# First raw-Bass version of the fused conditioned projection and top-2 mixture-of-experts FFN: subject projection, routing with on-chip slot tables, expert tiles, combine, RMS norm and residual

A Trainium2 kernel in raw Bass, reviewed for correctness before it was run.

## The reference

~~~python
import numpy as np
import jax
import jax.numpy as jnp
def _softmax(x, axis=-1):
    return jax.nn.softmax(x, axis=axis)
def _gelu(x):
    return jax.nn.gelu(x, approximate=True)
def _silu(x):
    return jax.nn.silu(x)
def _sigmoid(x):
    return jax.nn.sigmoid(x)
def _layernorm(x, axis=-1, eps=1e-05):
    m = jnp.mean(x, axis=axis, keepdims=True)
    v = jnp.var(x, axis=axis, keepdims=True)
    return (x - m) / jnp.sqrt(v + eps)
def _scatter_add(tgt, idx, src, axis=0):
    return tgt.at[idx].add(src)
def _segment_sum(src, seg, n):
    return jax.ops.segment_sum(src, seg, n)
kernel_name = 'mk_adaln_ffn_d1_seqx_r4_9cc64b'
def setup_inputs(seed: int=0):
    np.random.seed(seed)
    _w = jnp.asarray
    def _rec_inputs():
        import jax
        import jax.numpy as jnp
        _rk = jax.random.key(seed)
        x = -0.000125 + 0.9999 * jax.random.normal(jax.random.fold_in(_rk, 1), (64, 64, 512), jnp.float32)
        _lenS = 64 - jax.random.randint(jax.random.fold_in(_rk, 7), (64,), 0, max(1, 64 // 4) + 1, jnp.int32)
        _lenS2 = 64 - jax.random.randint(jax.random.fold_in(_rk, 8), (64,), 0, max(1, 64 // 4) + 1, jnp.int32)
        itok_B_0_7 = jax.random.randint(jax.random.fold_in(_rk, 11), (64,), 0, 8, jnp.int32)
        fside_8xS_0 = -0.00162727 + 0.0609077 * jax.random.normal(jax.random.fold_in(_rk, 12), (8, 64), jnp.float32)
        return (x, itok_B_0_7, fside_8xS_0)
    x, itok_B_0_7, fside_8xS_0 = _rec_inputs()
    def _L0_cond_setup():
        import jax, jax.numpy as jnp
        import numpy as np
        B, C, T = (64, 64, 512)
        D, N = (64, 8)
        key = jax.random.key(seed)
        k_x, k_s, k_w, k_b = jax.random.split(key, 4)
        scale = 1.0 / np.sqrt(C)
        x = jax.random.normal(k_x, (B, C, T), dtype=jnp.float32)
        subjects = jax.random.randint(k_s, (B,), 0, N, dtype=jnp.int64)
        weights = jax.random.normal(k_w, (N, C, D), dtype=jnp.float32) * scale
        bias = jax.random.normal(k_b, (N, D), dtype=jnp.float32) * scale
        return {'x': x, 'subjects': subjects, 'weights': weights, 'bias': bias}
    _L0_cond_all = _L0_cond_setup()
    _L0_cond_in = {k: v for k, v in _L0_cond_all.items() if k in ('weights',)}
    del _L0_cond_all
    def _L0_ffn_setup():
        import jax, jax.numpy as jnp
        import numpy as np
        TOP_K = 2
        EPS = 1e-06
        key = jax.random.key(seed)
        ks = jax.random.split(key, 5)
        B, S, D, E = (4, 512, 512, 8)
        sd = 1.0 / np.sqrt(D)
        return {'x': jax.random.normal(ks[0], (B, S, D), jnp.float32), 'router_w': jax.random.normal(ks[1], (D, E), jnp.float32) * sd, 'router_b': jnp.zeros((E,), jnp.float32), 'expert_w': jax.random.normal(ks[2], (E, D, D), jnp.float32) * sd, 'expert_b': jnp.zeros((E, D), jnp.float32), 'proj_w': jax.random.normal(ks[3], (D, D), jnp.float32) * sd, 'proj_b': jnp.zeros((D,), jnp.float32), 'norm_w': jnp.ones((D,), jnp.float32)}
    _L0_ffn_all = _L0_ffn_setup()
    _L0_ffn_in = {k: v for k, v in _L0_ffn_all.items() if k in ('router_w', 'router_b', 'expert_w', 'expert_b', 'proj_w', 'proj_b', 'norm_w')}
    del _L0_ffn_all
    return {'x': x, 'itok_B_0_7': itok_B_0_7, 'fside_8xS_0': fside_8xS_0, 'L0_cond_weights': _L0_cond_in['weights'], 'L0_ffn_router_w': _L0_ffn_in['router_w'], 'L0_ffn_router_b': _L0_ffn_in['router_b'], 'L0_ffn_expert_w': _L0_ffn_in['expert_w'], 'L0_ffn_expert_b': _L0_ffn_in['expert_b'], 'L0_ffn_proj_w': _L0_ffn_in['proj_w'], 'L0_ffn_proj_b': _L0_ffn_in['proj_b'], 'L0_ffn_norm_w': _L0_ffn_in['norm_w']}
def reference(x, itok_B_0_7, fside_8xS_0, L0_cond_weights, L0_ffn_router_w, L0_ffn_router_b, L0_ffn_expert_w, L0_ffn_expert_b, L0_ffn_proj_w, L0_ffn_proj_b, L0_ffn_norm_w):
    import jax
    import jax.numpy as jnp
    def _L0_cond_ref(x, subjects, weights, bias):
        import jax, jax.numpy as jnp
        import numpy as np
        B, C, T = (64, 64, 512)
        D, N = (64, 8)
        w = weights[subjects]
        b = bias[subjects]
        out = jnp.einsum('bct,bcd->bdt', x, w)
        out = out + b[:, :, None]
        return out
    def _L0_ffn_ref(x, router_w, router_b, expert_w, expert_b, proj_w, proj_b, norm_w):
        import jax, jax.numpy as jnp
        import numpy as np
        TOP_K = 2
        EPS = 1e-06
        B, S, D = x.shape
        E = router_b.shape[0]
        logits = jnp.einsum('bsd,de->bse', x, router_w) + router_b
        topk_vals, topk_idx = jax.lax.top_k(logits, TOP_K)
        topk_w = jax.nn.softmax(topk_vals, axis=-1)
        full_w = jnp.sum(jax.nn.one_hot(topk_idx, E, dtype=x.dtype) * topk_w[..., None], axis=-2)
        xf = x.reshape(-1, D)
        h = jnp.einsum('td,edf->etf', xf, expert_w) + expert_b[:, None, :]
        expert_out = jax.nn.silu(h)
        combined = jnp.einsum('etf,te->tf', expert_out, full_w.reshape(-1, E)).reshape(B, S, D)
        out = jnp.einsum('bsd,df->bsf', combined, proj_w) + proj_b
        y = x + out
        rms = jnp.sqrt(jnp.mean(y * y, axis=-1, keepdims=True) + EPS)
        return norm_w * (y / rms)
    x = x + _L0_ffn_ref(_L0_cond_ref(x, itok_B_0_7, L0_cond_weights, fside_8xS_0), L0_ffn_router_w, L0_ffn_router_b, L0_ffn_expert_w, L0_ffn_expert_b, L0_ffn_proj_w, L0_ffn_proj_b, L0_ffn_norm_w)
    return x
_drawn_inputs = setup_inputs
def setup_inputs(seed=0):
    import zlib
    import numpy as np
    out = dict(_drawn_inputs(seed))
    spreads = {'L0_ffn_router_b': (0.0, 0.1),
     'L0_ffn_expert_b': (0.0, 0.1),
     'L0_ffn_proj_b': (0.0, 0.1),
     'L0_ffn_norm_w': (1.0, 0.2)}
    factors = {}
    for name, (base, spread) in spreads.items():
        noise = np.random.default_rng([zlib.crc32(name.encode()), seed]).standard_normal(out[name].shape)
        drawn = base * np.exp(spread * noise) if base else spread * noise
        out[name] = jnp.asarray(drawn.astype(out[name].dtype))
    for name, factor in factors.items():
        out[name] = (out[name] * factor).astype(out[name].dtype)
    return out
~~~

## The kernel

A first version; none has passed the check yet.

The kernel projects each sample with its subject's weights and routes the 4096 rows to two of eight experts. It ranks the rows per expert with matmuls and builds a slot-to-token table in PSUM, so that only 71 tiles of expert work run instead of 256. Rows are gathered by indirect DMA, multiplied by resident expert weights split into float32r high and low parts, passed through SiLU and stored. They are then gathered back per token for the gated sum, projection, RMS norm and residual. Five engine programs run rings of four slots under hand-written semaphores, and SBUF regions are reused between phases.

~~~python
from contextlib import ExitStack
import concourse.bass as bass
from concourse import mybir
F32 = mybir.dt.float32
F32R = mybir.dt.float32r
F16 = mybir.dt.float16
BF16 = mybir.dt.bfloat16
I32 = mybir.dt.int32
U32 = mybir.dt.uint32
ALU = mybir.AluOpType
ACT = mybir.ActivationFunctionType
AX = mybir.AxisListType
P = 128
TOP_K = 2
RING = 4
LOG_P = 7
EPS = 1e-6
def run_tiles(eng, n, body):
    for s in range(RING):
        body(s, s, 0)
    turns = (n - 1) // RING
    with eng.Fori(1, turns) as turn:
        for s in range(RING):
            body(turn * RING + s, s, turn)
    for t in range(turns * RING, n):
        body(t, t % RING, turns)
def from_tile(t, k):
    return not isinstance(t, int) or t >= k
def adaln_moe_ffn(nc, x, subject, side, cond_w, router_w, router_b, expert_w, expert_b, proj_w, proj_b, norm_w, out):
    B, C, T = x.shape
    E, _, D = cond_w.shape
    assert B * D % P == 0 and 2 * C == P and 2 * D == P and side.shape == (E, D)
    NT = B * D // P
    KC = T // P
    assert KC == RING and E == NT // RING == 8 and T == 512
    SLOT_TILES = TOP_K * NT + E - 1
    LOCAL = NT
    NC = E * LOCAL
    SHIFT_LOCAL = LOCAL.bit_length() - 1
    W_EXPERT = KC * T
    SHIFT_W, SHIFT_B = W_EXPERT.bit_length() - 1, T.bit_length() - 1
    MID = NT * P // 2
    x_rows = x.rearrange("b c t -> (b c) t")
    out_rows = out.rearrange("b c t -> (b c) t")
    w_rows = expert_w.rearrange("e k f -> (e k) f")
    z_dram = nc.dram_tensor("z_rows", [NT * P, T], F32).ap()
    y_dram = nc.dram_tensor("expert_rows", [SLOT_TILES * P, T], F32).ap()
    base = (nc.sbuf_base + 63) // 64 * 64
    top = [base]
    def sb(name, shape, dt, at=None):
        size = 1
        for n in shape[1:]:
            size *= n
        size *= {F32: 4, F32R: 4, I32: 4, U32: 4, F16: 2, BF16: 2}[dt]
        size = (size + 31) // 32 * 32
        where = top[0] if at is None else at[0]
        if at is None:
            top[0] += size
        else:
            at[0] += size
        return nc.alloc_sbuf_tensor_at(name, shape, dt, offset=where).ap()
    w_at = top[0]
    w_hi = sb("w_hi", [P, E * W_EXPERT], F32R)
    w_lo = sb("w_lo", [P, E * W_EXPERT], F32R)
    eb_all = sb("eb_all", [P, E * T], F32)
    rows = sb("rows", [P, 14, T], F32)
    X_RAW, Z_ROW, Z_T, W_RAW, Z_SLOT, Y_SLOT = 0, 4, 8, 10, 0, 4
    part_hi = sb("part_hi", [P, 2, T], F32R)
    part_lo = sb("part_lo", [P, 2, T], F32R)
    early_at = top[0]
    early = [early_at]
    cw_raw = sb("cw_raw", [P, E, D], F32, early)
    cw_parts = sb("cw_parts", [P, E, 2, D], F32R, early)
    bd = sb("bd", [P, RING, 2, P], F32R, early)
    oh_slot = sb("oh_slot", [P, RING * TOP_K, P], F16, early)
    oh_combo = sb("oh_combo", [P, RING * TOP_K, NC], F16, early)
    early_end = early[0]
    late = [early_at]
    p_hi = sb("p_hi", [P, KC * T], F32R, late)
    p_lo = sb("p_lo", [P, KC * T], F32R, late)
    top[0] = max(early_end, late[0])
    over = [w_at]
    ya = sb("ya", [P, RING, T], F32, over)
    yb = sb("yb", [P, RING, T], F32, over)
    comb = sb("comb", [P, 2, T], F32, over)
    z_res = sb("z_res", [P, RING, T], F32, over)
    x_res = sb("x_res", [P, RING, T], F32, over)
    yv = sb("yv", [P, 2, T], F32, over)
    o_row = sb("o_row", [P, RING, T], F32, over)
    junk = sb("junk", [P, T], F32, over)
    pb_all = sb("pb_all", [P, T], F32, over)
    nw_all = sb("nw_all", [P, T], F32, over)
    ident = sb("ident", [P, P], F32)
    tri = sb("tri", [P, P], BF16)
    ones = sb("ones", [P, P], BF16)
    iota_combo = sb("iota_combo", [P, NC], F16)
    zeros_16 = sb("zeros_16", [P, P], F16)
    iota_e = sb("iota_e", [P, E], F32)
    iota_t = sb("iota_t", [P, SLOT_TILES], F32)
    token = sb("token", [P, NT], F32)
    subj = sb("subj", [P, B], I32)
    subj_f = sb("subj_f", [P, B], F32)
    side_t = sb("side_t", [P, E], F32)
    bias_sel = sb("bias_sel", [P, NT, E], F32)
    bias = sb("bias", [P, NT], F32)
    rw = sb("rw", [P, KC, E], F32)
    rb = sb("rb", [P, E], F32)
    lg = sb("lg", [P, RING, E], F32)
    v8 = sb("v8", [P, RING, 8], F32)
    i8 = sb("i8", [P, RING, 8], U32)
    idx_f = sb("idx_f", [P, RING, TOP_K], F32)
    oh_all = sb("oh_all", [P, NT, TOP_K, E], BF16)
    chosen = sb("chosen", [P, 1 + RING, E], BF16)
    chosen_sum = sb("chosen_sum", [P, E], F32)
    rank_sel = sb("rank_sel", [P, RING, TOP_K, E], F32)
    rank_all = sb("rank_all", [P, NT, TOP_K], F32)
    rank_i = sb("rank_i", [P, RING, TOP_K], I32)
    slot_i = sb("slot_i", [P, RING, TOP_K], I32)
    local_i = sb("local_i", [P, RING, TOP_K], I32)
    slot_f = sb("slot_f", [P, RING, TOP_K], F32)
    combo_f = sb("combo_f", [P, RING, TOP_K], F32)
    gap = sb("gap", [P, NT], F32)
    gates = sb("gates", [P, NT, TOP_K], F32)
    gate_den = sb("gate_den", [P, NT], F32)
    token_of = sb("token_of", [P, NC], I32)
    cnt_i = sb("cnt_i", [P, E], I32)
    tiles_i = sb("tiles_i", [P, E], I32)
    tiles_f = sb("tiles_f", [P, E], F32)
    zeros = sb("zeros", [P, E], F32)
    tiles_incl = sb("tiles_incl", [P, E], F32)
    tiles_excl = sb("tiles_excl", [P, E], F32)
    step_e = sb("step_e", [P, E], F32)
    passed = rows[0:1, Z_T:Z_T + 2, :].rearrange("p s t -> p (s t)")[:, 0:SLOT_TILES * E].rearrange("p (t e) -> p t e", e=E)
    combo_row = sb("combo_row", [1, SLOT_TILES], F32)
    combo_i = sb("combo_i", [1, SLOT_TILES], I32)
    w_off = sb("w_off", [1, SLOT_TILES], I32)
    b_off = sb("b_off", [1, SLOT_TILES], I32)
    base_sel = rows[:, Z_T, :].rearrange("p (t k e) -> p t k e", k=TOP_K, e=E)
    base_row = sb("base_row", [P, NT, TOP_K], F32)
    slot_row = sb("slot_row", [P, NT, TOP_K], I32)
    idx_ring = sb("idx_ring", [P, RING], I32)
    idx2_ring = sb("idx2_ring", [P, RING, TOP_K], I32)
    eps_c = sb("eps_c", [P, 1], F32)
    ssq = sb("ssq", [P, RING], F32)
    rms = sb("rms", [P, RING], F32)
    rinv = sb("rinv", [P, RING], F32)
    assert top[0] <= nc.sbuf_top, (top[0], nc.sbuf_top)
    with ExitStack() as ctx:
        bank = [ctx.enter_context(nc.psum_tensor(f"bank{i}", [P, T], F32)) for i in range(8)]
        ps_z, ps_zt = bank[0:2], bank[2:4]
        ps_logit, ps_rank, ps_table, ps_count = bank[4:8]
        ps_gt, ps_h = bank[0:2], bank[2:4]
        ps_ct, ps_o = bank[4:6], bank[6:8]
        def sem(name):
            return ctx.enter_context(nc.semaphore(name))
        x_loaded = [sem(f"x_loaded{s}") for s in range(RING)]
        w_loaded = [sem(f"w_loaded{s}") for s in range(RING)]
        z_stored = [sem(f"z_stored{s}") for s in range(RING)]
        zg_loaded = [sem(f"zg_loaded{s}") for s in range(RING)]
        y_stored = [sem(f"y_stored{s}") for s in range(RING)]
        ya_loaded = [sem(f"ya_loaded{s}") for s in range(RING)]
        yb_loaded = [sem(f"yb_loaded{s}") for s in range(RING)]
        xz_loaded = [sem(f"xz_loaded{s}") for s in range(RING)]
        o_stored = [sem(f"o_stored{s}") for s in range(RING)]
        subj_loaded, small_loaded, cw_loaded, eb_loaded, pn_loaded = (
            sem(n) for n in ("subj_loaded", "small_loaded", "cw_loaded", "eb_loaded", "pn_loaded"))
        ident_zero, consts_ready, bd_zero, chain0 = (sem(n) for n in ("ident_zero", "consts_ready", "bd_zero", "chain0"))
        cw_hi_done, cw_ready, bias_ready = (sem(n) for n in ("cw_hi_done", "cw_ready", "bias_ready"))
        bd_ready, x_hi_done, x_split = sem("bd_ready"), sem("x_hi_done"), sem("x_split")
        z_mm, z_ready, zt_mm, zt_ready, logit_mm = (sem(n) for n in ("z_mm", "z_ready", "zt_mm", "zt_ready", "logit_mm"))
        w_hi_done, w_lo_done = sem("w_hi_done"), sem("w_lo_done")
        logit_copied, chosen_ready, rank_mm, rank_read = (
            sem(n) for n in ("logit_copied", "chosen_ready", "rank_mm", "rank_read"))
        onehot_ready, table_mm = sem("onehot_ready"), sem("table_mm")
        dve_step = sem("dve_step")
        onehot_step, tail_step = sem("onehot_step"), sem("tail_step")
        sum_ready, count_mm, table_read, tiles_known, rows_known = (
            sem(n) for n in ("sum_ready", "count_mm", "table_read", "tiles_known", "rows_known"))
        gate_exp, gates_ready = sem("gate_exp"), sem("gates_ready")
        p_hi_done, p_lo_done = sem("p_hi_done"), sem("p_lo_done")
        idx_ready, g_tr, g_hi_done, g_split, h_mm, h_read, y_ready = (
            sem(n) for n in ("idx_ready", "g_tr", "g_hi_done", "g_split", "h_mm", "h_read", "y_ready"))
        idx2_ready, ca_done, c_done, c_tr, c_hi_done, c_split, o_mm, u_done, yv_done, ssq_done, rms_done, rinv_done, n_done, o_done = (
            sem(n) for n in ("idx2_ready", "ca_done", "c_done", "c_tr", "c_hi_done", "c_split", "o_mm", "u_done",
                             "yv_done", "ssq_done", "rms_done", "rinv_done", "n_done", "o_done"))
        passed_pool, passed_dve = sem("passed_pool"), sem("passed_dve")
        block = ctx.enter_context(nc.Block())
        @block.sync
        def _(sp):
            for half in range(2):
                sp.dma_start(cw_raw[half * C:(half + 1) * C, :, :], cond_w.rearrange("e c d -> c e d")).then_inc(cw_loaded, 16)
            sp.dma_start(subj[:, :], subject.partition_broadcast(P)).then_inc(subj_loaded, 16)
            with nc.allow_non_contiguous_dma("8 x 64 side table, turned on its way in"):
                for half in range(2):
                    sp.dma_start(side_t[half * D:(half + 1) * D, :], side.rearrange("e d -> d e")).then_inc(small_loaded, 16)
            sp.dma_start(rw[:, :, :], router_w.rearrange("(c k) e -> k c e", k=P)).then_inc(small_loaded, 16)
            sp.dma_start(rb[:, :], router_b.partition_broadcast(P)).then_inc(small_loaded, 16)
            def store_z(t, s, turn):
                sp.wait_ge(z_ready, t + 1)
                sp.dma_start(z_dram[bass.ds(t * P, P), :], rows[:, Z_ROW + s, :]).then_inc(z_stored[s], 16)
            def routing(t, s, turn):
                if from_tile(t, RING):
                    sp.wait_ge(x_split, t - RING + 1)
                sp.dma_start(rows[:, X_RAW + s, :], x_rows[bass.ds(t * P, P), :]).then_inc(x_loaded[s], 16)
                if from_tile(t, RING):
                    sp.wait_ge(w_lo_done, t - RING + 1)
                sp.dma_start(rows[:, W_RAW + s, :], w_rows[bass.ds(t * P, P), :]).then_inc(w_loaded[s], 16)
                if from_tile(t, 3):
                    store_z(t - 3, (s + 1) % RING, None)
            run_tiles(sp, NT, routing)
            for t in range(NT - 3, NT):
                store_z(t, t % RING, None)
            for s in range(RING):
                sp.wait_ge(w_lo_done, NT - RING + s + 1)
                sp.dma_start(rows[:, W_RAW + s, :], proj_w[s * P:(s + 1) * P, :]).then_inc(w_loaded[s], 16)
            sp.dma_start(eb_all[:, :], expert_b.rearrange("e f -> (e f)").partition_broadcast(P)).then_inc(eb_loaded, 16)
            def store_y(t, s, turn):
                sp.wait_ge(y_ready, t + 1)
                sp.dma_start(y_dram[bass.ds(t * P, P), :], rows[:, Y_SLOT + s, :]).then_inc(y_stored[s], 16)
            run_tiles(sp, SLOT_TILES, store_y)
            sp.wait_ge(h_mm, SLOT_TILES)
            sp.dma_start(pb_all[:, :], proj_b.partition_broadcast(P)).then_inc(pn_loaded, 16)
            sp.dma_start(nw_all[:, :], norm_w.partition_broadcast(P)).then_inc(pn_loaded, 16)
            def store_o(t, s):
                sp.wait_ge(o_done, t + 1)
                sp.dma_start(out_rows[bass.ds(t * P, P), :], o_row[:, s, :]).then_inc(o_stored[s], 16)
            def output(t, s, turn):
                if from_tile(t, RING):
                    sp.wait_ge(yv_done, t - RING + 1)
                    sp.wait_ge(o_done, t - RING + 1)
                sp.dma_start(z_res[:, s, :], z_dram[bass.ds(t * P, P), :]).then_inc(xz_loaded[s], 16)
                sp.dma_start(x_res[:, s, :], x_rows[bass.ds(t * P, P), :]).then_inc(xz_loaded[s], 16)
                if from_tile(t, RING):
                    store_o(t - RING, s)
            run_tiles(sp, NT, output)
            for t in range(NT - RING, NT):
                store_o(t, t % RING)
            for s in range(RING):
                sp.wait_ge(o_stored[s], 16 * (NT // RING))
        @block.gpsimd
        def _(pool):
            g = nc.gpsimd
            def waited():
                pool.sem_inc(passed_pool, 1)
            g.memset(ident[:, :], 0.0).then_inc(ident_zero, 1)
            g.memset(tri[:, :], 1.0).then_inc(ident_zero, 1)
            g.memset(ones[:, :], 1.0).then_inc(consts_ready, 1)
            g.memset(eps_c[:, :], EPS).then_inc(consts_ready, 1)
            g.memset(zeros[:, :], 0.0).then_inc(consts_ready, 1)
            g.memset(chosen[:, 0, :], 0.0).then_inc(sum_ready, 1)
            g.memset(zeros_16[:, :], 0.0).then_inc(consts_ready, 1)
            g.iota(iota_combo[:, :], [[1, NC]], base=0, channel_multiplier=0,
                   allow_small_or_imprecise_dtypes=True).then_inc(consts_ready, 1)
            g.iota(iota_e[:, :], [[1, E]], base=0, channel_multiplier=0,
                   allow_small_or_imprecise_dtypes=True).then_inc(consts_ready, 1)
            g.iota(iota_t[:, :], [[1, SLOT_TILES]], base=0, channel_multiplier=0,
                   allow_small_or_imprecise_dtypes=True).then_inc(consts_ready, 1)
            g.iota(token[:, :], [[P, NT]], base=-MID, channel_multiplier=1,
                   allow_small_or_imprecise_dtypes=True).then_inc(consts_ready, 1)
            pool.wait_ge(ident_zero, 2)
            g.affine_select(out=ident[:, :], in_=ident[:, :], compare_op=ALU.not_equal, fill=1.0, base=0,
                            pattern=[[-1, P]], channel_multiplier=1).then_inc(consts_ready, 1)
            g.affine_select(out=tri[:, :], in_=tri[:, :], compare_op=ALU.is_gt, fill=0.0, base=0,
                            pattern=[[1, P]], channel_multiplier=-1).then_inc(consts_ready, 1)
            def w_lo_part(t, s):
                pool.wait_ge(w_hi_done, t + 1)
                flat = bass.ds(t * T, T)
                g.tensor_tensor(w_lo[:, flat], rows[:, W_RAW + s, :], w_hi[:, flat].bitcast(F32),
                                ALU.subtract).then_inc(w_lo_done, 1)
            def routing(t, s, turn):
                pool.wait_ge(x_loaded[s], 16 * (turn + 1))
                if from_tile(t, 2):
                    pool.wait_ge(z_mm, t - 1)
                waited()
                g.tensor_copy(part_hi[:, s % 2, :], rows[:, X_RAW + s, :]).then_inc(x_hi_done, 1)
                if from_tile(t, 2):
                    w_lo_part(t - 2, (s + 2) % RING)
            run_tiles(pool, NT, routing)
            for t in range(NT - 2, NT):
                w_lo_part(t, t % RING)
            for s in range(RING):
                pool.wait_ge(z_stored[s], 16 * (NT // RING))
            pool.wait_ge(x_split, NT)
            pool.wait_ge(tiles_known, 1)
            pool.wait_ge(table_read, 1)
            def gather(t, s, turn):
                combo = pool.value_load(combo_i[0:1, bass.ds(t, 1)], min_val=0, max_val=NC - 1)
                if from_tile(t, RING):
                    pool.wait_ge(zg_loaded[s], 16 * turn)
                    pool.wait_ge(g_tr, t - RING + 1)
                    waited()
                g.tensor_copy(idx_ring[:, s:s + 1], token_of[:, bass.ds(combo, 1)]).then_inc(idx_ready, 1)
                pool.wait_ge(idx_ready, t + 1)
                waited()
                g.indirect_dma_start(rows[:, Z_SLOT + s, :], None, z_dram[:, :],
                                     bass.IndirectOffsetOnAxis(idx_ring[:, s:s + 1], 0)).then_inc(zg_loaded[s], 16)
            run_tiles(pool, SLOT_TILES, gather)
            for s in range(RING):
                pool.wait_ge(y_stored[s], 16 * ((SLOT_TILES - s + RING - 1) // RING))
            pool.wait_ge(rows_known, 1)
            pool.wait_ge(h_mm, SLOT_TILES)
            pool.wait_ge(pn_loaded, 32)
            def add_x(t, s):
                pool.wait_ge(n_done, t + 1)
                g.tensor_tensor(o_row[:, s, :], o_row[:, s, :], x_res[:, s, :], ALU.add).then_inc(o_done, 1)
            def output(t, s, turn):
                if from_tile(t, RING):
                    pool.wait_ge(ya_loaded[s], 16 * turn)
                    pool.wait_ge(yb_loaded[s], 16 * turn)
                    pool.wait_ge(c_done, t - RING + 1)
                    waited()
                g.tensor_copy(idx2_ring[:, s, :], slot_row[:, bass.ds(t, 1), :].rearrange("p t k -> p (t k)")).then_inc(idx2_ready, 1)
                pool.wait_ge(idx2_ready, t + 1)
                waited()
                for k, (dst, loaded) in enumerate(((ya, ya_loaded), (yb, yb_loaded))):
                    g.indirect_dma_start(dst[:, s, :], None, y_dram[:, :],
                                         bass.IndirectOffsetOnAxis(idx2_ring[:, s, k:k + 1], 0)).then_inc(loaded[s], 16)
                pool.wait_ge(xz_loaded[s], 32 * (turn + 1))
                g.tensor_tensor(z_res[:, s, :], z_res[:, s, :], pb_all[:, :], ALU.add).then_inc(u_done, 1)
                if from_tile(t, 3):
                    add_x(t - 3, (s + 1) % RING)
            run_tiles(pool, NT, output)
            for t in range(NT - 3, NT):
                add_x(t, t % RING)
        @block.scalar
        def _(act):
            a = nc.scalar
            act.wait_ge(cw_loaded, 32)
            a.activation(cw_parts[:, :, 0, :], cw_raw[:, :, :], ACT.Copy).then_inc(cw_hi_done, 1)
            act.wait_ge(bias_ready, 1)
            def routing(t, s, turn):
                act.wait_ge(z_mm, t + 1)
                if from_tile(t, RING):
                    act.wait_ge(z_stored[s], 16 * turn)
                    act.wait_ge(zt_mm, t - RING + 1)
                a.activation(rows[:, Z_ROW + s, :], ps_z[s % 2][:, :], ACT.Identity,
                             bias=bias[:, bass.ds(t, 1)]).then_inc(z_ready, 1)
                act.wait_ge(w_loaded[s], 16 * (turn + 1))
                a.activation(w_hi[:, bass.ds(t * T, T)], rows[:, W_RAW + s, :], ACT.Copy).then_inc(w_hi_done, 1)
                act.wait_ge(zt_mm, t + 1)
                if from_tile(t, 2):
                    act.wait_ge(logit_mm, t - 1)
                a.activation(rows[:, Z_T + s % 2, :], ps_zt[s % 2][:, :], ACT.Copy).then_inc(zt_ready, 1)
            run_tiles(act, NT, routing)
            act.wait_ge(dve_step, NT // RING * 9)
            a.activation(gates[:, :, 1], gap[:, :], ACT.Exp).then_inc(gate_exp, 1)
            act.wait_ge(table_mm, RING * TOP_K + NT * TOP_K)
            act.wait_ge(x_split, NT)
            for s in range(RING):
                act.wait_ge(w_loaded[s], 16 * (NT // RING + 1))
                a.activation(p_hi[:, s * T:(s + 1) * T], rows[:, W_RAW + s, :], ACT.Copy).then_inc(p_hi_done, 1)
            def silu(t, s):
                act.wait_ge(h_read, t + 1)
                a.activation(rows[:, Y_SLOT + s, :], rows[:, Y_SLOT + s, :], ACT.Silu).then_inc(y_ready, 1)
            def expert(t, s, turn):
                act.wait_ge(g_tr, t + 1)
                if from_tile(t, 2):
                    act.wait_ge(h_mm, t - 1)
                a.activation(part_hi[:, s % 2, :], ps_gt[s % 2][:, :], ACT.Copy).then_inc(g_hi_done, 1)
                if from_tile(t, 1):
                    silu(t - 1, (s + 3) % RING)
            run_tiles(act, SLOT_TILES, expert)
            silu(SLOT_TILES - 1, (SLOT_TILES - 1) % RING)
            act.wait_ge(h_mm, SLOT_TILES)
            act.wait_ge(gates_ready, 1)
            def scale_a(t, s, turn):
                act.wait_ge(ya_loaded[s], 16 * (turn + 1))
                if from_tile(t, 2):
                    act.wait_ge(c_tr, t - 1)
                a.activation(comb[:, s % 2, :], ya[:, s, :], ACT.Copy,
                             scale=gates[:, bass.ds(t, 1), 0]).then_inc(ca_done, 1)
            def rms_of(t, s):
                act.wait_ge(yv_done, t + 1)
                a.activation(junk[:, :], yv[:, s % 2, :], ACT.Square, accum_out=ssq[:, s:s + 1]).then_inc(ssq_done, 1)
                act.wait_ge(ssq_done, t + 1)
                a.activation(rms[:, s:s + 1], ssq[:, s:s + 1], ACT.Sqrt, bias=eps_c[:, :], scale=1.0 / T).then_inc(rms_done, 1)
            scale_a(0, 0, 0)
            def output(t, s, turn):
                if not (isinstance(t, int) and t == NT - 1):
                    scale_a(t + 1, (s + 1) % RING, turn + (s + 1) // RING)
                act.wait_ge(c_tr, t + 1)
                if from_tile(t, 2):
                    act.wait_ge(o_mm, t - 1)
                a.activation(part_hi[:, s % 2, :], ps_ct[s % 2][:, :], ACT.Copy).then_inc(c_hi_done, 1)
                if from_tile(t, 1):
                    rms_of(t - 1, (s + 3) % RING)
            run_tiles(act, NT, output)
            rms_of(NT - 1, (NT - 1) % RING)
        @block.vector
        def _(dve):
            v = nc.vector
            def waited():
                dve.sem_inc(passed_dve, 1)
            v.memset(bd[:, :, :, :].bitcast(F32), 0.0).then_inc(bd_zero, 1)
            dve.wait_ge(cw_hi_done, 1)
            v.tensor_tensor(cw_parts[:, :, 1, :], cw_raw[:, :, :], cw_parts[:, :, 0, :].bitcast(F32),
                            ALU.subtract).then_inc(cw_ready, 2)
            dve.wait_ge(subj_loaded, 16)
            v.tensor_copy(subj_f[:, :], subj[:, :]).then_inc(chain0, 1)
            dve.wait_ge(chain0, 1)
            dve.wait_ge(consts_ready, 10)
            for half in range(2):
                lane = slice(half * D, (half + 1) * D)
                mine = subj_f.rearrange("p (t h) -> p h t", h=2)[lane, half, :]
                v.tensor_tensor(bias_sel[lane, :, :], mine.unsqueeze(2).to_broadcast([D, NT, E]),
                                iota_e[lane, :].unsqueeze(1).to_broadcast([D, NT, E]), ALU.is_equal).then_inc(chain0, 1)
            dve.wait_ge(chain0, 3)
            dve.wait_ge(small_loaded, 64)
            v.tensor_tensor(bias_sel[:, :, :], bias_sel[:, :, :], side_t[:, :].unsqueeze(1).to_broadcast([P, NT, E]),
                            ALU.mult).then_inc(chain0, 1)
            dve.wait_ge(chain0, 4)
            v.tensor_reduce(bias[:, :], bias_sel[:, :, :], AX.X, ALU.add).then_inc(bias_ready, 1)
            STEPS = 9
            def x_lo(t, s):
                dve.wait_ge(x_hi_done, t + 1)
                v.tensor_tensor(part_lo[:, s % 2, :], rows[:, X_RAW + s, :], part_hi[:, s % 2, :].bitcast(F32),
                                ALU.subtract).then_inc(x_split, 1)
            def choose(grp):
                done = grp * STEPS
                dve.wait_ge(logit_mm, (grp + 1) * RING)
                v.tensor_tensor(lg[:, :, :], ps_logit[:, 0:RING * E].rearrange("p (t e) -> p t e", e=E),
                                rb[:, :].unsqueeze(1).to_broadcast([P, RING, E]), ALU.add).then_inc(logit_copied, 1)
                dve.wait_ge(logit_copied, grp + 1)
                waited()
                for j in range(RING):
                    m = v.max(v8[:, j, :], lg[:, j, :])
                m.then_inc(dve_step, 1)
                dve.wait_ge(dve_step, done + 1)
                waited()
                for j in range(RING):
                    m = v.max_index(i8[:, j, :], v8[:, j, :], lg[:, j, :])
                m.then_inc(dve_step, 1)
                v.tensor_tensor(gap[:, bass.ds(grp * RING, RING)], v8[:, :, 1], v8[:, :, 0], ALU.subtract).then_inc(dve_step, 1)
                dve.wait_ge(dve_step, done + 3)
                v.tensor_copy(idx_f[:, :, :], i8[:, :, 0:TOP_K]).then_inc(dve_step, 1)
                dve.wait_ge(dve_step, done + 4)
                v.tensor_tensor(oh_all[:, bass.ds(grp * RING, RING), :, :],
                                idx_f[:, :, :].unsqueeze(3).to_broadcast([P, RING, TOP_K, E]),
                                iota_e[:, :].unsqueeze(1).unsqueeze(1).to_broadcast([P, RING, TOP_K, E]),
                                ALU.is_equal).then_inc(dve_step, 1)
                dve.wait_ge(dve_step, done + 5)
                oh = oh_all[:, bass.ds(grp * RING, RING), :, :]
                v.tensor_tensor(chosen[:, 1:1 + RING, :], oh[:, :, 0, :], oh[:, :, 1, :], ALU.add).then_inc(chosen_ready, 1)
            def place(grp):
                done = grp * STEPS
                dve.wait_ge(rank_mm, grp + 1)
                v.tensor_tensor(rank_sel[:, :, :, :], oh_all[:, bass.ds(grp * RING, RING), :, :],
                                ps_rank[:, 0:RING * E].rearrange("p (t e) -> p t e", e=E).unsqueeze(2).to_broadcast([P, RING, TOP_K, E]),
                                ALU.mult).then_inc(rank_read, 1)
                v.tensor_reduce(chosen_sum[:, :], chosen[:, :, :].rearrange("p t e -> p e t"), AX.X, ALU.add).then_inc(dve_step, 1)
                dve.wait_ge(rank_read, grp + 1)
                v.tensor_reduce(rank_all[:, bass.ds(grp * RING, RING), :], rank_sel[:, :, :, :], AX.X, ALU.add).then_inc(dve_step, 1)
                dve.wait_ge(dve_step, done + 7)
                v.tensor_copy(chosen[:, 0, :], chosen_sum[:, :]).then_inc(sum_ready, 1)
                v.tensor_copy(rank_i[:, :, :], rank_all[:, bass.ds(grp * RING, RING), :]).then_inc(dve_step, 1)
                dve.wait_ge(dve_step, done + 8)
                v.tensor_scalar(slot_i[:, :, :], rank_i[:, :, :], P - 1, None, ALU.bitwise_and)
                m = v.tensor_scalar(local_i[:, :, :], rank_i[:, :, :], LOG_P, None, ALU.arith_shift_right)
                m.then_inc(dve_step, 1)
                dve.wait_ge(dve_step, done + 9)
            def one_hots(grp):
                v.tensor_copy(slot_f[:, :, :], slot_i[:, :, :]).then_inc(onehot_step, 1)
                v.scalar_tensor_tensor(combo_f[:, :, :], idx_f[:, :, :], float(LOCAL), local_i[:, :, :],
                                       ALU.mult, ALU.add).then_inc(onehot_step, 1)
                dve.wait_ge(onehot_step, 2 * (grp + 1))
                for n in range(RING * TOP_K):
                    j, k = n // TOP_K, n % TOP_K
                    seq = grp * (RING * TOP_K) + n
                    dve.wait_ge(table_mm, seq + 1)
                    v.tensor_scalar(oh_slot[:, n, :], iota_combo[:, 0:P], slot_f[:, j, k:k + 1],
                                    token[:, bass.ds(grp * RING + j, 1)], ALU.is_equal, ALU.mult)
                    v.tensor_scalar(oh_combo[:, n, :], iota_combo[:, :], combo_f[:, j, k:k + 1], None,
                                    ALU.is_equal).then_inc(onehot_ready, 1)
            def subject_weights(t, s):
                if from_tile(t, RING):
                    dve.wait_ge(z_mm, t - RING + 1)
                for half in range(2):
                    who = dve.value_load(subj[0:1, bass.ds(2 * t + half, 1)], min_val=0, max_val=E - 1)
                    lane = slice(half * C, (half + 1) * C)
                    mine = cw_parts.rearrange("p e h d -> p e (h d)")[lane, bass.ds(who, 1), :]
                    v.tensor_copy(bd[lane, s, :, half * D:(half + 1) * D],
                                  mine.rearrange("p e (h d) -> p (e h) d", h=2).bitcast(F32)).then_inc(bd_ready, 1)
            dve.wait_ge(cw_ready, 2)
            dve.wait_ge(bd_zero, 1)
            def routing(t, s, turn):
                subject_weights(t, s)
                x_lo(t, s)
                if from_tile(t, RING):
                    grp = turn - 1
                    if s == 1:
                        choose(grp)
                    if s == 2:
                        place(grp)
                    if s == 3:
                        one_hots(grp)
            run_tiles(dve, NT, routing)
            last = NT // RING - 1
            choose(last)
            place(last)
            one_hots(last)
            dve.wait_ge(count_mm, 1)
            n_tail = [0]
            def link(ins):
                n_tail[0] += 1
                ins.then_inc(tail_step, 1)
                dve.wait_ge(tail_step, n_tail[0])
            link(v.tensor_scalar(cnt_i[:, :], ps_count[:, 0:E], float(P - 1), None, ALU.add))
            link(v.tensor_scalar(tiles_i[:, :], cnt_i[:, :], LOG_P, None, ALU.arith_shift_right))
            link(v.tensor_copy(tiles_f[:, :], tiles_i[:, :]))
            link(v.tensor_tensor_scan(tiles_incl[:, :], tiles_f[:, :], zeros[:, :], 0.0, ALU.add, ALU.add))
            link(v.tensor_scalar(step_e[:, :], tiles_f[:, :], -1.0, float(LOCAL), ALU.mult, ALU.add))
            shape = [1, SLOT_TILES, E]
            link(v.tensor_tensor(passed[:, :, :], tiles_incl[0:1, :].unsqueeze(1).to_broadcast(shape),
                                 iota_t[0:1, :].unsqueeze(2).to_broadcast(shape), ALU.is_le))
            link(v.tensor_tensor(passed[:, :, :], passed[:, :, :], step_e[0:1, :].unsqueeze(1).to_broadcast(shape), ALU.mult))
            link(v.tensor_reduce(combo_row[:, :], passed[:, :, :], AX.X, ALU.add))
            link(v.tensor_tensor(combo_row[:, :], combo_row[:, :], iota_t[0:1, :], ALU.add))
            link(v.tensor_scalar(combo_i[:, :], combo_row[:, :], float(NC - 1), None, ALU.min))
            link(v.tensor_scalar(w_off[:, :], combo_i[:, :], SHIFT_LOCAL, SHIFT_W, ALU.arith_shift_right, ALU.arith_shift_left))
            v.tensor_scalar(b_off[:, :], combo_i[:, :], SHIFT_LOCAL, SHIFT_B, ALU.arith_shift_right, ALU.arith_shift_left).then_inc(tiles_known, 1)
            dve.wait_ge(table_mm, RING * TOP_K + NT * TOP_K)
            v.tensor_scalar(token_of[:, :], ps_table[:, 0:NC], float(MID), None, ALU.add).then_inc(table_read, 1)
            link(v.tensor_tensor(tiles_excl[:, :], tiles_incl[:, :], tiles_f[:, :], ALU.subtract))
            dve.wait_ge(logit_mm, NT)
            link(v.tensor_tensor(base_sel, oh_all[:, :, :, :], tiles_excl[:, :].unsqueeze(1).unsqueeze(1).to_broadcast([P, NT, TOP_K, E]), ALU.mult))
            link(v.tensor_reduce(base_row[:, :, :], base_sel, AX.X, ALU.add))
            v.scalar_tensor_tensor(slot_row[:, :, :], base_row[:, :, :], float(P), rank_all[:, :, :], ALU.mult, ALU.add).then_inc(rows_known, 1)
            dve.wait_ge(gate_exp, 1)
            link(v.tensor_scalar(gate_den[:, :], gates[:, :, 1], 1.0, None, ALU.add))
            link(v.reciprocal(gates[:, :, 0], gate_den[:, :]))
            v.tensor_tensor(gates[:, :, 1], gates[:, :, 1], gates[:, :, 0], ALU.mult).then_inc(gates_ready, 1)
            for s in range(RING):
                dve.wait_ge(p_hi_done, s + 1)
                v.tensor_tensor(p_lo[:, s * T:(s + 1) * T], rows[:, W_RAW + s, :], p_hi[:, s * T:(s + 1) * T].bitcast(F32),
                                ALU.subtract).then_inc(p_lo_done, 1)
            dve.wait_ge(eb_loaded, 16)
            def h_bias(t, s, turn):
                which = dve.value_load(b_off[0:1, bass.ds(t, 1)], min_val=0, max_val=(E - 1) * T)
                dve.wait_ge(h_mm, t + 1)
                if from_tile(t, RING):
                    dve.wait_ge(y_stored[s], 16 * turn)
                v.tensor_tensor(rows[:, Y_SLOT + s, :], ps_h[s % 2][:, :], eb_all[:, bass.ds(which, T)],
                                ALU.add).then_inc(h_read, 1)
            def expert(t, s, turn):
                dve.wait_ge(g_hi_done, t + 1)
                v.tensor_tensor(part_lo[:, s % 2, :], ps_gt[s % 2][:, :], part_hi[:, s % 2, :].bitcast(F32),
                                ALU.subtract).then_inc(g_split, 1)
                if from_tile(t, 1):
                    h_bias(t - 1, (s + 3) % RING, turn if s else turn - 1)
            run_tiles(dve, SLOT_TILES, expert)
            h_bias(SLOT_TILES - 1, (SLOT_TILES - 1) % RING, (SLOT_TILES - 1) // RING)
            def add_b(t, s, turn):
                dve.wait_ge(ca_done, t + 1)
                dve.wait_ge(yb_loaded[s], 16 * (turn + 1))
                v.scalar_tensor_tensor(comb[:, s % 2, :], yb[:, s, :], gates[:, bass.ds(t, 1), 1], comb[:, s % 2, :],
                                       ALU.mult, ALU.add).then_inc(c_done, 1)
            def residual(t, s):
                dve.wait_ge(o_mm, t + 1)
                dve.wait_ge(u_done, t + 1)
                if from_tile(t, 2):
                    dve.wait_ge(n_done, t - 1)
                v.tensor_tensor(yv[:, s % 2, :], ps_o[s % 2][:, :], z_res[:, s, :], ALU.add).then_inc(yv_done, 1)
            def normalise(t, s, turn):
                dve.wait_ge(rms_done, t + 1)
                v.reciprocal(rinv[:, s:s + 1], rms[:, s:s + 1]).then_inc(rinv_done, 1)
                dve.wait_ge(rinv_done, t + 1)
                if from_tile(t, RING):
                    dve.wait_ge(o_stored[s], 16 * turn)
                v.scalar_tensor_tensor(o_row[:, s, :], yv[:, s % 2, :], rinv[:, s:s + 1], nw_all[:, :],
                                       ALU.mult, ALU.mult).then_inc(n_done, 1)
            add_b(0, 0, 0)
            dve.wait_ge(pn_loaded, 32)
            def output(t, s, turn):
                if not (isinstance(t, int) and t == NT - 1):
                    add_b(t + 1, (s + 1) % RING, turn + (s + 1) // RING)
                dve.wait_ge(c_hi_done, t + 1)
                v.tensor_tensor(part_lo[:, s % 2, :], ps_ct[s % 2][:, :], part_hi[:, s % 2, :].bitcast(F32),
                                ALU.subtract).then_inc(c_split, 1)
                if from_tile(t, 1):
                    residual(t - 1, (s + 3) % RING)
                if from_tile(t, 2):
                    normalise(t - 2, (s + 2) % RING, turn if s >= 2 else turn - 1)
            run_tiles(dve, NT, output)
            normalise(NT - 2, (NT - 2) % RING, NT // RING - 1)
            residual(NT - 1, (NT - 1) % RING)
            normalise(NT - 1, (NT - 1) % RING, NT // RING - 1)
        @block.tensor
        def _(pe):
            m = nc.tensor
            def products(dst, lhs_hi, lhs_lo, rhs):
                n = len(rhs)
                for c in range(n):
                    rhs_hi, rhs_lo = rhs[c]
                    m.matmul(dst, lhs_hi[c], rhs_hi, start=(c == 0), stop=False)
                    m.matmul(dst, lhs_hi[c], rhs_lo, start=False, stop=False)
                    last = m.matmul(dst, lhs_lo[c], rhs_hi, start=False, stop=(c == n - 1))
                return last
            def z_product(t, s):
                pe.wait_ge(x_split, t + 1)
                pe.wait_ge(bd_ready, 2 * (t + 1))
                if from_tile(t, 2):
                    pe.wait_ge(z_ready, t - 1)
                products(ps_z[s % 2][:, :], [bd[:, s, 0, :]], [bd[:, s, 1, :]],
                         [(part_hi[:, s % 2, :], part_lo[:, s % 2, :])]).then_inc(z_mm, 1)
            def ranks(grp):
                pe.wait_ge(chosen_ready, grp + 1)
                pe.wait_ge(sum_ready, grp + 1)
                dst = ps_rank[:, 0:RING * E]
                m.matmul(dst, tri[:, :], chosen[:, 1:1 + RING, :].rearrange("p t e -> p (t e)"), start=True, stop=False)
                for j in range(RING):
                    n = RING - j
                    last = m.matmul(ps_rank[:, j * E:RING * E].rearrange("p (t e) -> p t e", e=E), ones[:, :],
                                    chosen[:, j, :].unsqueeze(1).to_broadcast([P, n, E]), start=False, stop=(j == RING - 1))
                last.then_inc(rank_mm, 1)
            def table(grp):
                for n in range(RING * TOP_K):
                    seq = grp * (RING * TOP_K) + n
                    pe.wait_ge(onehot_ready, seq + 1)
                    final = isinstance(grp, int) and grp == NT // RING - 1 and n == RING * TOP_K - 1
                    m.matmul(ps_table[:, 0:NC], oh_slot[:, n, :], oh_combo[:, n, :], start=False, stop=final,
                             skip_group_check=True).then_inc(table_mm, 1)
            pe.wait_ge(consts_ready, 10)
            pe.wait_ge(small_loaded, 64)
            z_product(0, 0)
            m.matmul(ps_table[:, 0:NC], zeros_16[:, :], iota_combo[:, :], start=True, stop=False,
                     skip_group_check=True).then_inc(table_mm, RING * TOP_K)
            def routing(t, s, turn):
                if not (isinstance(t, int) and t == NT - 1):
                    z_product(t + 1, (s + 1) % RING)
                pe.wait_ge(z_ready, t + 1)
                if from_tile(t, 2):
                    pe.wait_ge(zt_ready, t - 1)
                for c in range(KC):
                    tr = m.transpose(ps_zt[s % 2][:, c * P:(c + 1) * P], rows[:, Z_ROW + s, c * P:(c + 1) * P], ident[:, :])
                tr.then_inc(zt_mm, 1)
                if s == 1 and from_tile(t, RING):
                    ranks(turn - 1)
                if s == 3 and from_tile(t, RING):
                    table(turn - 1)
                pe.wait_ge(zt_ready, t + 1)
                if s == 0 and from_tile(t, RING):
                    pe.wait_ge(logit_copied, turn)
                for c in range(KC):
                    mm = m.matmul(ps_logit[:, s * E:(s + 1) * E], rows[:, Z_T + s % 2, c * P:(c + 1) * P], rw[:, c, :],
                                  start=(c == 0), stop=(c == KC - 1))
                mm.then_inc(logit_mm, 1)
            run_tiles(pe, NT, routing)
            last = NT // RING - 1
            ranks(last)
            pe.wait_ge(sum_ready, last + 2)
            m.matmul(ps_count[:, 0:E], ones[:, :], chosen[:, 0, :], start=True, stop=True).then_inc(count_mm, 1)
            table(last)
            pe.wait_ge(w_lo_done, NT)
            pe.wait_ge(tiles_known, 1)
            def turn_rows(t, s, turn):
                pe.wait_ge(zg_loaded[s], 16 * (turn + 1))
                if from_tile(t, 2):
                    pe.wait_ge(g_split, t - 1)
                for c in range(KC):
                    tr = m.transpose(ps_gt[s % 2][:, c * P:(c + 1) * P], rows[:, Z_SLOT + s, c * P:(c + 1) * P], ident[:, :])
                tr.then_inc(g_tr, 1)
            turn_rows(0, 0, 0)
            def expert(t, s, turn):
                if not (isinstance(t, int) and t == SLOT_TILES - 1):
                    turn_rows(t + 1, (s + 1) % RING, turn + (s + 1) // RING)
                at = pe.value_load(w_off[0:1, bass.ds(t, 1)], min_val=0, max_val=(E - 1) * W_EXPERT)
                pe.wait_ge(g_split, t + 1)
                if from_tile(t, 2):
                    pe.wait_ge(h_read, t - 1)
                cols = [slice(c * P, (c + 1) * P) for c in range(KC)]
                products(ps_h[s % 2][:, :], [part_hi[:, s % 2, c] for c in cols], [part_lo[:, s % 2, c] for c in cols],
                         [(w_hi[:, bass.ds(at + c * T, T)], w_lo[:, bass.ds(at + c * T, T)]) for c in range(KC)]).then_inc(h_mm, 1)
            run_tiles(pe, SLOT_TILES, expert)
            pe.wait_ge(p_lo_done, KC)
            def turn_comb(t, s):
                pe.wait_ge(c_done, t + 1)
                if from_tile(t, 2):
                    pe.wait_ge(c_split, t - 1)
                for c in range(KC):
                    tr = m.transpose(ps_ct[s % 2][:, c * P:(c + 1) * P], comb[:, s % 2, c * P:(c + 1) * P], ident[:, :])
                tr.then_inc(c_tr, 1)
            turn_comb(0, 0)
            def output(t, s, turn):
                if not (isinstance(t, int) and t == NT - 1):
                    turn_comb(t + 1, (s + 1) % RING)
                pe.wait_ge(c_split, t + 1)
                if from_tile(t, 2):
                    pe.wait_ge(yv_done, t - 1)
                cols = [slice(c * P, (c + 1) * P) for c in range(KC)]
                products(ps_o[s % 2][:, :], [part_hi[:, s % 2, c] for c in cols], [part_lo[:, s % 2, c] for c in cols],
                         [(p_hi[:, c * T:(c + 1) * T], p_lo[:, c * T:(c + 1) * T]) for c in range(KC)]).then_inc(o_mm, 1)
            run_tiles(pe, NT, output)
_INS = ['x', 'itok_B_0_7', 'fside_8xS_0', 'L0_cond_weights', 'L0_ffn_router_w', 'L0_ffn_router_b', 'L0_ffn_expert_w',
        'L0_ffn_expert_b', 'L0_ffn_proj_w', 'L0_ffn_proj_b', 'L0_ffn_norm_w']
_OUTS = [((64, 64, 512), 'float32')]
def kernel(**inputs):
    import numpy as _np
    import concourse.bacc as _bacc
    from concourse import mybir as _mybir
    from concourse.bass_utils import run_bass_kernel_spmd as _run
    nc = _bacc.Bacc("TRN2", target_bir_lowering=False, num_devices=1)
    arrays, args = {}, []
    for name in _INS:
        a = _np.ascontiguousarray(inputs[name])
        arrays[f"in_{name}_dram"] = a
        args.append(nc.dram_tensor(f"in_{name}_dram", a.shape, _mybir.dt.from_np(a.dtype), kind="ExternalInput").ap())
    for i, (shape, dtype) in enumerate(_OUTS):
        dt = _mybir.dt.from_np(_np.dtype(dtype))
        args.append(nc.dram_tensor(f"out_{i}_dram", shape, dt, kind="ExternalOutput").ap())
    adaln_moe_ffn(nc, *args)
    r = _run(nc, [arrays], core_ids=[0])
    got = tuple(r.results[0][f"out_{i}_dram"] for i in range(len(_OUTS)))
    return got[0]
~~~

## The check

The check is the build for the chip, then a run in the instruction-level simulator with its race detector on. The run must end, and the outputs must be finite and agree with the reference within bounds. The ways it can end:

A. it passes
B. a data race: two accesses to the same memory (SBUF, PSUM or DRAM) that nothing orders, a PSUM bank conflict among them
C. a semaphore race: a wait that different increments can meet, or an increment or clear that is not ordered with a wait and can change what the wait sees
D. deadlock or hang: instructions wait on each other for ever, whether the build finds the cycle, the simulator stops, or the run times out
E. NaN or inf turns up in an output or on the way
F. wrong values: finite, but they differ from the reference by more than the check allows
G. a read of memory that was never written or still holds another tile's data, or an access out of bounds
H. the build refuses the kernel: no space, an operand or instruction that the hardware rules do not allow, or a check of the builder such as low-precision accumulation
I. the chip stops the program with an error

## The review, before the run

**Sizes.** NT=32, SLOT_TILES=71, NC=256. `run_tiles` covers 0–3, then turns 1–6 (or 1–16), then 28–31 (or 68–70), so every tile runs once. SBUF comes to about 196 KiB of large buffers plus 9.7 KiB of small ones, roughly 205.7 KiB. The Trainium skill's SBUF page gives about 208 KiB usable, so this is tight but fits. The `over` set takes 54 KiB, inside the 64 KiB of `w_hi`. Early and late overlays are both exactly 16 KiB.

**Overlays.**
- `p_hi` lands on `cw_raw`, `cw_parts` and `bd`. ACT has waited `z_mm` 32 in its last routing tile, `x_split` NT and `table_mm` 72, so all old readers are done. `p_lo` follows `p_hi_done`.
- `over` buffers: SP, Pool and ACT each wait `h_mm` 71, and DVE does so in its last `h_bias`.
- Z_SLOT over X_RAW: Pool waits `x_split` NT.
- Y_SLOT over Z_ROW: ordered by the full `z_stored` wait, then gather, then `h_mm`.
- `passed` and `base_sel` over Z_T: `choose(7)` has waited `logit_mm` 32.

**PSUM.**
- Banks 0–3 change use after PE has waited `z_ready` and `zt_ready` 32.
- Banks 4–7 change use after `p_lo_done` 4, which follows DVE's last reads there.
- `ps_gt` and `ps_ct` are read by ACT, then by DVE after `g_hi_done` or `c_hi_done`, never together.
- `ps_logit` is rewritten only after `pe.wait_ge(logit_copied, turn)`.
- `ps_rank` is rewritten only after `sum_ready`, which DVE raises after its read.
- `ps_table` is opened by one zero matmul with start, has its bank to itself, and only accumulates afterwards.

**Counts.**
- `consts_ready` gets 8+2=10. `small_loaded` gets 64. `dve_step` gets 9 per group, 72 in all.
- `table_mm` starts at 8, so `seq + 1` is exactly the previous user of one-hot slot n. It ends at 72.
- `y_stored` needs 18, 18, 18, 17 stores, which `(SLOT_TILES - s + RING - 1) // RING` gives.
- `sum_ready` is raised by Pool and DVE, but DVE's first increment lies behind `rank_mm`, which lies behind Pool's.
- Each ring DMA semaphore has its previous turn consumed before the next DMA is issued.

**Deadlock.** The tight spots are group boundaries. `choose(g)` at DVE tile 4g+5 needs logits through 4g+3, and PE does not need DVE beyond `x_lo(4g+5)` to finish them. `place(g)` needs ranks from PE tile 4g+5, whose `z_product(4g+6)` needs `x_lo(4g+6)`, issued just before `place`. In the output phase, Pool issues the gather for t before it blocks on `xz_loaded`. `add_x(t-3)` needs `normalise(t-3)`, which needs only that gather. No cycle.

**Same-engine hazards.** Each DVE read-after-write has a wait. Unsignalled writes such as `slot_i` and `oh_slot` are covered by the next instruction's increment on the in-order engine. `b_off` raises only `tiles_known`, yet DVE waits on several later `tail_step` increments before loading it. ACT waits `ssq_done` before Sqrt. Pool waits `idx_ready` before the indirect DMA.

**Indices.** Token minus 2048 lies in −2048..2047, exact in fp16. Empty slots decode to row 2048, which is valid. `combo` is clamped to 255. `at + c * T` plus 512 ends at 16384, exactly the width of `w_hi`. The scan and `step_e` give 32e + local. Every y row is stored before it is gathered.

**Numerics.** Three float32r products on rounded halves leave about 1e-6 error, and logits use full fp32. With 4096 rows, a top-2 flip is unlikely. Running sums in bf16 stay at or below 32, so they are exact.

**Least trust.** Builder rules come first: `bd` is cleared through a `bitcast(F32)` view yet feeds float32r matmuls, Pool writes F32R, and engine instructions increment by 2 and 8. Next is the `ps_rank` group, whose stop matmul covers only the last eight columns. The group starts and stops in one bank with nothing between, so it should be accepted.

A 0.60, B 0.09, C 0.03, D 0.05, E 0.02, F 0.06, G 0.03, H 0.11, I 0.01

Forecast: A

## The result

The version passed the check.

## Why

The run passed. No earlier try and no run with a part left out is shown, so the reasons below are read from the code. Every slip named is not run.

**Rows per expert.** `SLOT_TILES = TOP_K * NT + E - 1` is 71. The 8192 choices fill 64 tiles, and rounding eight experts up adds at most 7. Tiles past the real total give a combo of at least 256, which `float(NC - 1), None, ALU.min` clamps to 255, so `at + c * T` plus 512 ends at 16384, the width of `w_hi`. Without the clamp, `value_load` and the weight slices would go out of range.

**The slot table.** `token` starts at `base=-MID`, so tokens are −2048..2047, exact in fp16. With base 0, odd tokens above 2048 would round and rows would be gathered for the wrong token. Each table cell receives at most one non-zero product. The opening matmul, which multiplies `zeros_16` by `iota_combo` with `start=True`, zeroes all 256 columns. The later ones use `start=False` in a bank that no other group uses until `ps_o` in the output phase, so no other start clears their written-bits while the table is built.

**Shared PSUM bank.** The logits of four tiles use `ps_logit[:, s * E:(s + 1) * E]`, each with its own start. A start clears bits over the whole bank, but no other column block is part-way through its products then, and the finished ones keep their data. `pe.wait_ge(logit_copied, turn)` holds back the next group. Dropping it would let PE write the bank while DVE reads it.

**Ranks.** `tri` counts earlier rows of the tile, and the four `ones` products add the running sum and the earlier tiles. `pe.wait_ge(sum_ready, grp + 1)` orders both the new running sum and DVE's read of `ps_rank`. DVE copies into `chosen[:, 0, :]` only after `rank_mm` and after the reduction to `chosen_sum`. The final count waits for `last + 2` = 9, which is Pool's one increment plus DVE's eight.

**One-hot ring.** The opening matmul adds 8 to `table_mm`. `dve.wait_ge(table_mm, seq + 1)` therefore asks for the previous group's matmul on the same slot, not the current one. An opening increment of 0 would make DVE wait for a matmul that itself needs this one-hot.

**Group boundaries.** DVE issues `x_lo(t, s)` before `choose`, `place` or `one_hots` in the same trip. PE at trip 4g+5 needs `x_lo(4g+6)` before `ranks(g)`, and DVE issues it just before `place(g)` blocks on `rank_mm`. With `place` moved ahead of `x_lo`, the two would wait on each other.

**Output pipeline.** In DVE, `normalise(t-3)` sits in trip t−1 behind `add_b(t)`. Pool issues the gather for t before `add_x(t - 3, ...)`. The reverse order would close a cycle.

**Memory used again.** The `over` buffers lie on `w_hi`, and every first user stands behind `h_mm` 71. SP reloads `z_dram` with no `z_stored` wait of its own. `h_mm` covers it, because PE's expert tiles need `zg_loaded`, and Pool gathers only after waiting on all `z_stored`.

**Not settled.** The pass gives neither the numeric margin nor how close any row came to a changed top-2 choice. The purpose of `passed_pool` and `passed_dve`, which nothing waits on, is not shown.

## On a chip

No chip run is shown, so float32r rounding and the real timing of the engines and DMA queues stay open. The Trainium skill's page on ScalarE activation LUTs says exp and sqrt are spline approximations with loose budgets (400 and 65536 ULP), and nothing shown says whether the simulator reproduces those errors for `ACT.Exp`, `ACT.Silu` and `ACT.Sqrt`.

## The review in hindsight

The forecast was right. Among the steps that supported it were the checks against a hang: `x_lo(4g+6)` comes before `place(g)`, `table_mm` starts at 8, and the Pool gather is issued before `add_x(t-3)`. Each was a place where a hang was possible, and the code's order or the starting count closes it.

At least two accesses went unexamined. The review called `ps_logit` safe because of `logit_copied`, but did not ask what each tile's `start=(c == 0)` does to the other three column blocks of that bank. It is safe because none of those blocks is part-way through its products at that start. The review also did not trace SP's reload of `z_dram` into `z_res`, which has no `z_stored` wait of its own and is ordered through `h_mm`, `zg_loaded` and Pool's waits.

The largest share left for failure, 0.11 on H, rested on builder rules such as the `bitcast(F32)` clear of `bd` and Pool writing F32R. No line closes those, so keeping some doubt there was reasonable.

## What to carry to other kernels

In a hand-synchronised pipeline, write down for each engine what it issues before each blocking wait, and check that the other side's next need is among those instructions. When a ring semaphore is given a head start, work out which earlier use the first and the general wait refer to. When several accumulation groups share a PSUM bank, check that every earlier group is finished before the next start, since the Trainium skill's PSUM page says a start clears the written-bits of the whole bank in the quadrants it writes.
